# A change to a kernel

A Trainium2 kernel in Tile for eight cores. Each change is traced through the code before it is run; then its result is given, and at the end why.

## The inputs

From the reference program:

~~~python
kernel_name = 'mk_xattn_ffn_d1_seqx_r8_a7a450'
~~~

The reference program's inputs, by name, type and shape, before any split over the cores:

~~~text
x: bfloat16 [16, 128, 256]
ctx_1024: bfloat16 [16, 128, 128]
L0_xattn_Wq: bfloat16 [256, 2048]
L0_xattn_Wk: bfloat16 [128, 2048]
L0_xattn_Wv: bfloat16 [128, 2048]
L0_xattn_Wo: bfloat16 [2048, 256]
L0_xattn_gq: bfloat16 [128]
L0_xattn_gk: bfloat16 [128]
L0_ffn_w_gate: bfloat16 [1024, 256]
L0_ffn_w_up: bfloat16 [1024, 256]
L0_ffn_w_down: bfloat16 [256, 1024]
L0_ffn_ln_weight: bfloat16 [1024]
~~~

## The kernel

This version passes the check below.

~~~python
from contextlib import nullcontext
import concourse.bass as bass
import concourse.tile as tile
from concourse import mybir
from concourse.masks import make_identity
BF = mybir.dt.bfloat16
F32 = mybir.dt.float32
I8 = mybir.dt.int8
ALU = mybir.AluOpType
ACT = mybir.ActivationFunctionType
AX = mybir.AxisListType
ALL = ("core_a", "core_b", "hbm")
GROUPS = [list(range(8))]
MAGIC = 12582912.0
WARM = 0
def input_shard_spec():
    return {
        "x": (ALL, None, None),
        "ctx_1024": (ALL, None, None),
        "L0_xattn_Wv": (None, ALL),
        "L0_xattn_Wo": (ALL, None),
        "L0_ffn_w_gate": (ALL, None),
        "L0_ffn_w_up": (ALL, None),
        "L0_ffn_w_down": (None, ALL),
    }
def bc(ap, n):
    return ap.unsqueeze(2).broadcast_to([ap.shape[0], ap.shape[1], n])
def run(*gens):
    gens = list(gens)
    while gens:
        for gen in list(gens):
            try:
                next(gen)
            except StopIteration:
                gens.remove(gen)
def kernel(tc, ins, outs):
    nc = tc.nc
    v, s, t, g = nc.vector, nc.scalar, nc.tensor, nc.gpsimd
    x, ctx = ins["x"], ins["ctx_1024"]
    Wq, Wk, Wv, Wo = (ins["L0_xattn_" + n] for n in ("Wq", "Wk", "Wv", "Wo"))
    wg, wu, wd, lnw = (ins["L0_ffn_" + n] for n in ("w_gate", "w_up", "w_down", "ln_weight"))
    out = outs[0]
    with tc.sbuf_pool(name="c", bufs=1) as c, tc.sbuf_pool(name="w", bufs=4) as w, \
            tc.psum_pool(name="pp", bufs=6) as pp, tc.psum_pool(name="pt", bufs=1) as pt, \
            tc.psum_pool(name="po", bufs=1) as po:
        x_sb = c.tile([128, 2, 256], BF, name="x_sb")
        ctx_sb = c.tile([128, 2, 128], BF, name="ctx_sb")
        wg_sb = c.tile([128, 256], BF, name="wg_sb")
        wu_sb = c.tile([128, 256], BF, name="wu_sb")
        wd_sb = c.tile([128, 2, 128], BF, name="wd_sb")
        wv_sb = c.tile([128, 256], BF, name="wv_sb")
        wo_sb = c.tile([128, 2, 256], BF, name="wo_sb")
        wk_sb = c.tile([128, 2048], BF, name="wk_sb")
        wq_sb = c.tile([128, 2, 2048], BF, name="wq_sb")
        lnw_sb = c.tile([128, 1024], BF, name="lnw_sb")
        gqk_b = c.tile([128, 2], BF, name="gqk_b")
        wq_v = Wq[:, :].rearrange("(a p) i -> p a i", p=128)
        nc.sync.dma_start(out=x_sb[:], in_=x[:, :, :].rearrange("b p d -> p b d"))
        nc.scalar.dma_start(out=ctx_sb[:], in_=ctx[:, :, :].rearrange("b p d -> p b d"))
        nc.sync.dma_start(out=wk_sb[:, :512], in_=Wk[:, :512])
        nc.scalar.dma_start(out=wq_sb[:, :, 0:512], in_=wq_v[:, :, 0:512])
        nc.sync.dma_start(out=wk_sb[:, 512:], in_=Wk[:, 512:])
        nc.scalar.dma_start(out=wq_sb[:, :, 512:1024], in_=wq_v[:, :, 512:1024])
        s.preload_act_table_set("natural_log_exp_and_others")
        nc.sync.dma_start(out=wg_sb[:], in_=wg[:, :])
        nc.sync.dma_start(out=wu_sb[:], in_=wu[:, :])
        nc.sync.dma_start(out=wd_sb[:], in_=wd[:, :].rearrange("(a p) i -> p a i", p=128))
        nc.sync.dma_start(out=gqk_b[:, 0:1], in_=ins["L0_xattn_gq"][:].unsqueeze(1))
        nc.sync.dma_start(out=gqk_b[:, 1:2], in_=ins["L0_xattn_gk"][:].unsqueeze(1))
        nc.sync.dma_start(out=wq_sb[:, :, 1024:], in_=wq_v[:, :, 1024:])
        nc.sync.dma_start(out=wv_sb[:], in_=Wv[:, :])
        nc.sync.dma_start(out=wo_sb[:], in_=Wo[:, :].rearrange("(a p) i -> p a i", p=128))
        nc.sync.dma_start(out=lnw_sb[:], in_=lnw[:].unsqueeze(0).broadcast_to([128, 1024]))
        warm = c.tile([128, 512], BF, name="warm")
        v.memset(warm[:], 0.0)
        ident = c.tile([128, 128], BF, name="ident")
        make_identity(nc, ident[:])
        ones_b = c.tile([128, 1], BF, name="ones_b")
        v.memset(ones_b[:], 1.0)
        ones_f = c.tile([128, 128], F32, name="ones_f")
        v.memset(ones_f[:], 1.0)
        mhalf = c.tile([128, 1], F32, name="mhalf")
        v.memset(mhalf[:], -0.5)
        half = c.tile([128, 1], F32, name="half")
        v.memset(half[:], 0.5)
        e5 = c.tile([128, 1], F32, name="e5")
        v.memset(e5[:], 1e-5)
        e5d = c.tile([128, 1], F32, name="e5d")
        v.memset(e5d[:], 128e-5)
        magic = c.tile([128, 1], F32, name="magic")
        v.memset(magic[:], MAGIC)
        wsum = c.tile([128, 4], F32, name="wsum")
        v.memset(wsum[:], 0.0)
        wsum_all = c.tile([128, 8, 4], F32, name="wsum_all")
        n_all = c.tile([128, 8, 512], BF, name="n_all")
        w_all = c.tile([128, 8, 768], BF, name="w_all")
        every = [c.tile([128, 8, 256], BF, name=f"every{b}") for b in range(2)]
        wmean = c.tile([128, 4], F32, name="wmean")
        wsc = c.tile([128, 4], F32, name="wsc")
        winv = c.tile([128, 4], F32, name="winv")
        gqk = c.tile([128, 1], F32, name="gqk")
        ctxT = c.tile([128, 2, 128], BF, name="ctxT")
        hT = c.tile([128, 2, 256], BF, name="hT")
        rqk = c.tile([128, 4, 2, 2, 4], F32, name="rqk")
        eT = c.tile([128, 2, 16, 128], BF, name="eT")
        knT = c.tile([128, 2, 16, 128], BF, name="knT")
        qnT = c.tile([128, 2, 16, 128], BF, name="qnT")
        uT = c.tile([128, 2, 16, 128], BF, name="uT")
        x2 = c.tile([128, 2, 256], F32, name="x2")
        fin = c.tile([128, 2, 256], BF, name="fin")
        wps = pp.tile([128, 512], F32, name="u")
        for i in range(8):
            t.matmul(wps[:], lhsT=warm[:, :128], rhs=warm[:], start=True, stop=True)
        with tc.collective(replica_groups=GROUPS, sems=5,
                           shared_outs=[wsum_all[:], n_all[:], w_all[:], every[0][:], every[1][:]]) as cc:
            def gather(i, dst, src):
                cc.remote_dma_broadcast_einops(dst, src, remote_sem=cc.sems[i], repeat="R p f -> S p R f")
            marks = {}
            def head():
                cT_ps = pp.tile([128, 2, 128], BF, name="u")
                for b in range(2):
                    t.transpose(cT_ps[:, b, :], ctx_sb[:, b, :], ident[:])
                v.tensor_copy(out=ctxT[:], in_=cT_ps[:])
                yield
                mv = c.tile([128, 2, 2], F32, name="mv0")
                for b in range(2):
                    st = w.tile([128, 6], F32, name="st")
                    v.bn_stats(out=st[:], in_=x_sb[:, b, :])
                    v.bn_aggr(out=mv[:, b, :], in_=st[:])
                rs = c.tile([128, 2], F32, name="rs0")
                s.activation(out=rs[:], in_=mv[:, :, 1], func=ACT.Ln, bias=e5[:])
                s.activation(out=rs[:], in_=rs[:], func=ACT.Exp, scale=-0.5)
                yield
                for b in range(2):
                    h = w.tile([128, 256], BF, name="h")
                    v.tensor_scalar(out=h[:], in0=x_sb[:, b, :], scalar1=mv[:, b, 0:1], scalar2=rs[:, b:b + 1],
                                    op0=ALU.subtract, op1=ALU.mult)
                    h_ps = pp.tile([128, 2, 128], BF, name="u")
                    for k in range(2):
                        t.transpose(h_ps[:, k, :], h[:, k * 128:(k + 1) * 128], ident[:])
                    last = v.tensor_copy(out=hT[:, :, b * 128:(b + 1) * 128], in_=h_ps[:])
                marks["hT"] = last
                yield
            def weights():
                with tc.issue_after(marks["hT"].ins):
                    v.tensor_reduce(out=wsum[:, 0:1], in_=wg_sb[:], axis=AX.X, op=ALU.add, apply_absolute_value=True)
                    v.tensor_reduce(out=wsum[:, 1:2], in_=wu_sb[:], axis=AX.X, op=ALU.add, apply_absolute_value=True)
                    v.tensor_reduce(out=wsum[:, 2:3], in_=wd_sb[:], axis=AX.XY, op=ALU.add, apply_absolute_value=True)
                    v.scalar_tensor_tensor(out=gqk[:], in0=gqk_b[:, 0:1], scalar=128.0 ** 0.5, in1=gqk_b[:, 1:2], op0=ALU.mult, op1=ALU.mult)
                gather(0, wsum_all[:], wsum[:])
                yield
                wvT_ps = pp.tile([128, 2, 128], BF, name="u")
                for j in range(2):
                    t.transpose(wvT_ps[:, j, :], wv_sb[:, j * 128:(j + 1) * 128], ident[:])
                wvT = c.tile([128, 2, 128], BF, name="wvT")
                v.tensor_copy(out=wvT[:], in_=wvT_ps[:])
                n_ps = pp.tile([128, 2, 256], F32, name="u")
                for j in range(2):
                    t.matmul(n_ps[:, j, :], lhsT=wvT[:, j, :], rhs=wo_sb[:, j, :], start=True, stop=True)
                n_sb = c.tile([128, 512], BF, name="n_sb")
                s.copy(out=n_sb[:], in_=n_ps[:].rearrange("p a b -> p (a b)"))
                gather(1, n_all[:], n_sb[:])
                yield
                yield
                cc.wait_inc(cc.sems[0], 16, acquire=[wsum_all[:]])
                wred = c.tile([128, 4], F32, name="wred")
                v.tensor_reduce(out=wred[:], in_=wsum_all[:].rearrange("p r f -> p f r"), axis=AX.X, op=ALU.add)
                wt_ps = pp.tile([128, 4], F32, name="u")
                t.matmul(wt_ps[:], lhsT=ones_f[:], rhs=wred[:], start=True, stop=True)
                v.tensor_scalar(out=wmean[:], in0=wt_ps[:], scalar1=1.0 / (1024 * 256), scalar2=1e-5, op0=ALU.mult, op1=ALU.max)
                v.reciprocal(out=winv[:], in_=wmean[:])
                g.tensor_scalar(out=wsc[:, 0:2], in0=wmean[:, 0:2], scalar1=1.0 / 127, scalar2=None, op0=ALU.mult)
                g.tensor_scalar(out=wsc[:, 2:4], in0=wmean[:, 1:3], scalar1=1.0 / 127, scalar2=None, op0=ALU.mult)
                g.tensor_scalar(out=wsc[:, 2:3], in0=wsc[:, 2:3], scalar1=1.0 / 32, scalar2=None, op0=ALU.mult)
                yield
                tern = c.tile([128, 3, 256], BF, name="tern")
                for i, src in enumerate((wg_sb[:], wu_sb[:], wd_sb[:].rearrange("p a b -> p (a b)"))):
                    f1 = w.tile([128, 256], F32, name="f1")
                    s.activation(out=f1[:], in_=src, func=ACT.Identity, scale=winv[:, i:i + 1], bias=magic[:])
                    v.tensor_scalar(out=tern[:, i, :], in0=f1[:], scalar1=MAGIC, scalar2=1.0, op0=ALU.subtract, op1=ALU.min)
                yield
                tT_ps = pp.tile([128, 6, 128], BF, name="u")
                for i in range(6):
                    t.transpose(tT_ps[:, i, :], tern[:, i // 2, (i % 2) * 128:(i % 2) * 128 + 128], ident[:])
                ternT = c.tile([128, 768], BF, name="ternT")
                v.tensor_scalar(out=ternT[:], in0=tT_ps[:].rearrange("p a b -> p (a b)"), scalar1=-1.0, scalar2=None, op0=ALU.max)
                gather(2, w_all[:], ternT[:])
                yield
                cc.wait_inc(cc.sems[1], 16, acquire=[n_all[:]])
                cc.wait_inc(cc.sems[2], 16, acquire=[w_all[:]])
            def norms(gr):
                ssp = pt.tile([128, 2, 2, 4], F32, name="t")
                for is_q in (0, 1):
                    for j2 in range(2):
                        kp = pp.tile([128, 2, 256], F32, name="u")
                        for j in range(2):
                            hh = gr * 4 + j2 * 2 + j
                            if is_q:
                                for k in range(2):
                                    t.matmul(kp[:, j, :], lhsT=wq_sb[:, k, hh * 128:(hh + 1) * 128], rhs=hT[:, k, :],
                                             start=k == 0, stop=k == 1)
                            else:
                                t.matmul(kp[:, j, :], lhsT=wk_sb[:, hh * 128:(hh + 1) * 128],
                                         rhs=ctxT[:].rearrange("p b k -> p (b k)"), start=True, stop=True)
                        k2 = w.tile([128, 2, 256], BF, name="k2")
                        s.activation(out=k2[:], in_=kp[:], func=ACT.Square)
                        for j in range(2):
                            for b in range(2):
                                jj = j2 * 2 + j
                                t.matmul(ssp[:, is_q, b, jj:jj + 1], lhsT=k2[:, j, b * 128:(b + 1) * 128],
                                         rhs=ones_b[:], start=True, stop=True)
                    yield
                r = rqk[:, gr, :, :, :].rearrange("p a b j -> p (a b j)")
                s.activation(out=r, in_=ssp[:].rearrange("p a b j -> p (a b j)"), func=ACT.Ln, bias=e5d[:])
                s.activation(out=r, in_=r, func=ACT.Exp, scale=-0.5)
                yield
            kq = {}
            def s1(b, gr):
                cols = slice(gr * 512, (gr + 1) * 512)
                for is_q in (0, 1):
                    kp = pp.tile([128, 4, 128], F32, name="u")
                    if is_q:
                        for k in range(2):
                            t.matmul(kp[:], lhsT=hT[:, k, b * 128:(b + 1) * 128], rhs=wq_sb[:, k, cols], start=k == 0, stop=k == 1)
                    else:
                        t.matmul(kp[:], lhsT=ctxT[:, b, :], rhs=wk_sb[:, cols], start=True, stop=True)
                    kn = w.tile([128, 4, 128], BF, name=f"kn{is_q}")
                    v.tensor_tensor(out=kn[:], in0=kp[:], in1=bc(rqk[:, gr, is_q, b, :], 128), op=ALU.mult)
                    kq[b, gr, is_q] = kn
            def s2(b, gr):
                hs = slice(gr * 4, gr * 4 + 4)
                for is_q in (0, 1):
                    kn = kq[b, gr, is_q]
                    kt = pp.tile([128, 4, 128], BF, name="u")
                    for j in range(4):
                        t.transpose(kt[:, j, :], kn[:, j, :], ident[:])
                    if is_q:
                        s.copy(out=qnT[:, b, hs, :], in_=kt[:])
                    elif b:
                        s.mul(out=knT[:, b, hs, :], in_=kt[:], mul=gqk[:])
                    else:
                        v.tensor_scalar(out=knT[:, b, hs, :], in0=kt[:], scalar1=gqk[:], scalar2=None, op0=ALU.mult)
            def s3(b, gr):
                h0 = gr * 4
                sc = pp.tile([128, 4, 128], F32, name="u")
                for j in range(4):
                    t.matmul(sc[:, j, :], lhsT=qnT[:, b, h0 + j, :], rhs=knT[:, b, h0 + j, :], start=True, stop=True)
                nmx = w.tile([128, 4], BF, name="nmx")
                v.tensor_reduce(out=nmx[:], in_=sc[:], axis=AX.X, op=ALU.max, negate=True)
                kq[b, gr, "m"] = nmx
            def s4(b, gr):
                h0 = gr * 4
                nmx = kq[b, gr, "m"]
                sT = pp.tile([128, 4, 128], F32, name="u")
                for j in range(4):
                    t.matmul(sT[:, j, :], lhsT=knT[:, b, h0 + j, :], rhs=qnT[:, b, h0 + j, :], start=True, stop=False)
                    t.matmul(sT[:, j, :], lhsT=nmx[:, j:j + 1].broadcast_to([128, 128]), rhs=ident[:], start=False, stop=True)
                e = s.activation(out=eT[:, b, h0:h0 + 4, :], in_=sT[:], func=ACT.Exp)
                if (b, gr) == (1, 3):
                    with tc.issue_after(e.ins):
                        s.preload_act_table_set("silu_and_others")
            def s5(b, gr):
                h0 = gr * 4
                up = pp.tile([128, 4, 128], F32, name="u")
                dn = pt.tile([128, 4], F32, name="t")
                for j in range(4):
                    t.matmul(dn[:, j:j + 1], lhsT=eT[:, b, h0 + j, :], rhs=ones_b[:], start=True, stop=True)
                    t.matmul(up[:, j, :], lhsT=eT[:, b, h0 + j, :], rhs=ctx_sb[:, b, :], start=True, stop=True)
                rd = w.tile([128, 4], F32, name="rd")
                v.reciprocal(out=rd[:], in_=dn[:])
                un = w.tile([128, 4, 128], BF, name="un")
                v.tensor_tensor(out=un[:], in0=up[:], in1=bc(rd[:], 128), op=ALU.mult)
                kq[b, gr, "u"] = un
            def s6(b, gr):
                h0 = gr * 4
                un = kq[b, gr, "u"]
                ut = pp.tile([128, 4, 128], BF, name="u")
                for j in range(4):
                    t.transpose(ut[:, j, :], un[:, j, :], ident[:])
                s.copy(out=uT[:, b, h0:h0 + 4, :], in_=ut[:])
            def s7(b, gr):
                if gr == 0:
                    kq[b, "o"] = po.tile([128, 256], F32, name="o")
                op = kq[b, "o"]
                for hh in range(gr * 4, gr * 4 + 4):
                    t.matmul(op[:], lhsT=uT[:, b, hh, :], rhs=n_all[:, hh // 2, (hh % 2) * 256:(hh % 2) * 256 + 256],
                             start=hh == 0, stop=hh == 15)
            def pipe():
                chunks = [(b, gr) for b in range(2) for gr in range(4)]
                stages = [s1, s2, s3, s4, s5, s6, s7]
                for it in range(len(chunks) + len(stages) - 1):
                    for k in range(len(stages) - 1, -1, -1):
                        if 0 <= it - k < len(chunks):
                            stages[k](*chunks[it - k])
                            yield
                    if it < 3:
                        yield from norms(it + 1)
                    yield "it"
            def warm_after(inst, n):
                for _ in range(n):
                    m = t.matmul(kq["warm"][:], lhsT=ident[:], rhs=warm[:], start=True, stop=True)
                    tc.add_manual_dep(m.ins, inst.ins.name, mybir.DependencyInfo(mybir.DependencyClass.Sync, mybir.DependencyReason.DATA),
                                      reason="warm")
            def ffn(b):
                op = kq[b, "o"]
                nw = WARM if b else 0
                if b:
                    kq["warm"] = pt.tile([128, 512], F32, name="t")
                i = v.tensor_tensor(out=x2[:, b, :], in0=op[:], in1=x_sb[:, b, :], op=ALU.add)
                warm_after(i, nw)
                yield
                st = w.tile([128, 6], F32, name="st")
                mv = w.tile([128, 2], F32, name="mv")
                v.bn_stats(out=st[:], in_=x2[:, b, :])
                v.bn_aggr(out=mv[:], in_=st[:])
                rs = w.tile([128, 1], F32, name="rs")
                va = w.tile([128, 1], F32, name="va")
                sd = w.tile([128, 1], F32, name="sd")
                g.tensor_scalar(out=va[:], in0=mv[:, 1:2], scalar1=1e-5, scalar2=None, op0=ALU.add)
                g.tensor_tensor(out=sd[:], in0=va[:], in1=half[:], op=ALU.pow)
                xc = w.tile([128, 256], F32, name="xc")
                i = v.tensor_scalar(out=xc[:], in0=x2[:, b, :], scalar1=mv[:, 0:1], scalar2=None, op0=ALU.subtract)
                warm_after(i, nw)
                am = w.tile([128, 1], F32, name="am")
                v.tensor_reduce(out=am[:], in_=xc[:], axis=AX.X, op=ALU.max, apply_absolute_value=True)
                yield
                v.tensor_scalar(out=am[:], in0=sd[:], scalar1=1e-5, scalar2=am[:], op0=ALU.mult, op1=ALU.max)
                sq = w.tile([128, 1], F32, name="sq")
                v.reciprocal(out=sq[:], in_=am[:])
                f2 = w.tile([128, 256], I8, name="f2")
                xq = w.tile([128, 256], BF, name="xq")
                i = v.tensor_scalar(out=f2[:], in0=xc[:], scalar1=sq[:], scalar2=127.0, op0=ALU.mult, op1=ALU.mult)
                warm_after(i, nw)
                v.tensor_copy(out=xq[:], in_=f2[:])
                xq_ps = pp.tile([128, 2, 128], BF, name="u")
                for k in range(2):
                    t.transpose(xq_ps[:, k, :], xq[:, k * 128:(k + 1) * 128], ident[:])
                xqT = w.tile([128, 2, 128], BF, name="xqT")
                v.tensor_copy(out=xqT[:], in_=xq_ps[:])
                g.tensor_tensor(out=rs[:], in0=va[:], in1=mhalf[:], op=ALU.pow)
                cg = w.tile([128, 4], F32, name="cg")
                g.tensor_scalar(out=cg[:], in0=wsc[:], scalar1=am[:], scalar2=rs[:], op0=ALU.mult, op1=ALU.mult)
                yield
                th = w.tile([128, 1024], F32, name="th")
                p = w.tile([128, 1024], BF, name="p")
                p2 = w.tile([128, 1024], BF, name="p2")
                pw = w.tile([128, 1024], BF, name="pw")
                ss = w.tile([128, 2], F32, name="ssp")
                am2 = w.tile([128, 2], F32, name="am2")
                hv = [slice(0, 512), slice(512, 1024)]
                GU = {}
                for n in range(2):
                    for P, off in (("G", 0), ("U", 256)):
                        ps_ = GU[P, n] = pp.tile([128, 512], F32, name="u")
                        for k in range(2):
                            t.matmul(ps_[:], lhsT=xqT[:, k, :],
                                     rhs=w_all[:, n * 4:n * 4 + 4, off + k * 128:off + k * 128 + 128], start=k == 0, stop=k == 1)
                    s.activation(out=th[:, hv[n]], in_=GU["G", n][:], func=ACT.Silu, scale=cg[:, 0:1])
                    yield
                ce = w.tile([128, 1], F32, name="ce")
                v.reciprocal(out=ce[:], in_=cg[:, 1:2])
                for n in range(2):
                    i = v.tensor_tensor(out=p[:, hv[n]], in0=th[:, hv[n]], in1=GU["U", n][:], op=ALU.mult)
                    warm_after(i, nw)
                    s.activation(out=p2[:, hv[n]], in_=p[:, hv[n]], func=ACT.Square, scale=cg[:, 2:3], accum_out=ss[:, n:n + 1])
                    v.tensor_tensor(out=pw[:, hv[n]], in0=p[:, hv[n]], in1=lnw_sb[:, hv[n]], op=ALU.mult)
                    yield
                for n in range(2):
                    i = v.tensor_reduce(out=am2[:, n:n + 1], in_=pw[:, hv[n]], axis=AX.X, op=ALU.max, apply_absolute_value=True)
                    warm_after(i, nw)
                yield
                ms = w.tile([128, 1], F32, name="ms")
                s2 = w.tile([128, 1], F32, name="s2")
                g.tensor_scalar(out=ms[:], in0=ss[:, 0:1], scalar1=ss[:, 1:2], scalar2=1e-6, op0=ALU.add, op1=ALU.add)
                g.tensor_tensor(out=s2[:], in0=ms[:], in1=half[:], op=ALU.pow)
                g.tensor_scalar(out=s2[:], in0=s2[:], scalar1=ce[:], scalar2=1e-5, op0=ALU.mult, op1=ALU.mult)
                m1 = w.tile([128, 1], F32, name="m1")
                v.scalar_tensor_tensor(out=m1[:], in0=am2[:, 0:1], scalar=am2[:, 1:2], in1=s2[:], op0=ALU.max, op1=ALU.max)
                qs = w.tile([128, 1], F32, name="qs")
                v.reciprocal(out=qs[:], in_=m1[:])
                dq = w.tile([128, 1], F32, name="dq")
                g.tensor_tensor(out=dq[:], in0=ms[:], in1=mhalf[:], op=ALU.pow)
                g.tensor_scalar(out=dq[:], in0=dq[:], scalar1=cg[:, 1:2], scalar2=wsc[:, 3:4], op0=ALU.mult, op1=ALU.mult)
                g.tensor_tensor(out=dq[:], in0=dq[:], in1=m1[:], op=ALU.mult)
                yield
                f3 = w.tile([128, 1024], I8, name="f3")
                hq = w.tile([128, 1024], BF, name="hq")
                hqT = w.tile([128, 8, 128], BF, name="hqT")
                y = pp.tile([128, 256], F32, name="u")
                for n in range(2):
                    i = v.tensor_scalar(out=f3[:, hv[n]], in0=pw[:, hv[n]], scalar1=qs[:], scalar2=127.0, op0=ALU.mult, op1=ALU.mult)
                    warm_after(i, nw)
                    if n:
                        v.tensor_copy(out=hq[:, hv[n]], in_=f3[:, hv[n]])
                    else:
                        s.copy(out=hq[:, hv[n]], in_=f3[:, hv[n]])
                    hq_ps = pp.tile([128, 4, 128], BF, name="u")
                    for i in range(4):
                        t.transpose(hq_ps[:, i, :], hq[:, n * 512 + i * 128:n * 512 + (i + 1) * 128], ident[:])
                    v.tensor_copy(out=hqT[:, n * 4:n * 4 + 4, :], in_=hq_ps[:])
                    yield
                for i in range(8):
                    t.matmul(y[:], lhsT=hqT[:, i, :], rhs=w_all[:, i, 512:768], start=i == 0, stop=i == 7)
                v.scalar_tensor_tensor(out=fin[:, b, :], in0=y[:], scalar=dq[:], in1=x2[:, b, :], op0=ALU.mult, op1=ALU.add)
                gather(3 + b, every[b][:], fin[:, b, :])
                yield
            def store(b):
                cc.wait_inc(cc.sems[3 + b], 16, acquire=[every[b][:]])
                nc.sync.dma_start(out=out[:, :, :].rearrange("(r b) p d -> p r b d", r=8)[:, :, b, :], in_=every[b][:])
            def steps(gen, n):
                for _ in range(n):
                    next(gen, None)
                    yield
            fw, f0 = weights(), ffn(0)
            run(head())
            run(norms(0), steps(fw, 2))
            p = pipe()
            for it in range(14):
                with tc.high_priority() if it >= 9 else nullcontext():
                    for m in p:
                        if m == "it":
                            break
                if 1 <= it:
                    next(fw, None)
                if it >= 10:
                    next(f0, None)
            with tc.high_priority():
                for m in p:
                    pass
            run(f0, ffn(1))
            store(0)
            store(1)
~~~

## The check

Each version is built for the chip and then run in the instruction-level simulator with its race detector on. The run must end, and the outputs must be finite and agree with the reference within bounds. A version can fail by a data race, a semaphore race, a deadlock, NaN or inf, wrong values, a read of memory that it has not written, or a refusal by the build. The simulator fills memory that was never written with NaN and refuses most reads of bytes that still belong to an earlier tile. Tile gives a tile its slot at its first write; tiles of one tag take their slots in the order in which the code first writes them, while other ready work may be reordered; a deadlock over slots is found when the kernel is built.

## Change 1, to the kernel above

~~~diff
--- before.py
+++ after.py
@@ -77,6 +77,8 @@
         make_identity(nc, ident[:])
         ones_b = c.tile([128, 1], BF, name="ones_b")
         v.memset(ones_b[:], 1.0)
+        ones_bb = c.tile([128, 128], BF, name="ones_bb")
+        v.memset(ones_bb[:], 1.0)
         ones_f = c.tile([128, 128], F32, name="ones_f")
         v.memset(ones_f[:], 1.0)
         mhalf = c.tile([128, 1], F32, name="mhalf")
@@ -101,7 +103,6 @@
         gqk = c.tile([128, 1], F32, name="gqk")
         ctxT = c.tile([128, 2, 128], BF, name="ctxT")
         hT = c.tile([128, 2, 256], BF, name="hT")
-        rqk = c.tile([128, 4, 2, 2, 4], F32, name="rqk")
         eT = c.tile([128, 2, 16, 128], BF, name="eT")
         knT = c.tile([128, 2, 16, 128], BF, name="knT")
         qnT = c.tile([128, 2, 16, 128], BF, name="qnT")
@@ -184,62 +185,38 @@
                     t.transpose(tT_ps[:, i, :], tern[:, i // 2, (i % 2) * 128:(i % 2) * 128 + 128], ident[:])
                 ternT = c.tile([128, 768], BF, name="ternT")
                 v.tensor_scalar(out=ternT[:], in0=tT_ps[:].rearrange("p a b -> p (a b)"), scalar1=-1.0, scalar2=None, op0=ALU.max)
+                cc.wait_inc(cc.sems[1], 16, acquire=[n_all[:]])
                 gather(2, w_all[:], ternT[:])
                 yield
-                cc.wait_inc(cc.sems[1], 16, acquire=[n_all[:]])
                 cc.wait_inc(cc.sems[2], 16, acquire=[w_all[:]])
-            def norms(gr):
-                ssp = pt.tile([128, 2, 2, 4], F32, name="t")
-                for is_q in (0, 1):
-                    for j2 in range(2):
-                        kp = pp.tile([128, 2, 256], F32, name="u")
-                        for j in range(2):
-                            hh = gr * 4 + j2 * 2 + j
-                            if is_q:
-                                for k in range(2):
-                                    t.matmul(kp[:, j, :], lhsT=wq_sb[:, k, hh * 128:(hh + 1) * 128], rhs=hT[:, k, :],
-                                             start=k == 0, stop=k == 1)
-                            else:
-                                t.matmul(kp[:, j, :], lhsT=wk_sb[:, hh * 128:(hh + 1) * 128],
-                                         rhs=ctxT[:].rearrange("p b k -> p (b k)"), start=True, stop=True)
-                        k2 = w.tile([128, 2, 256], BF, name="k2")
-                        s.activation(out=k2[:], in_=kp[:], func=ACT.Square)
-                        for j in range(2):
-                            for b in range(2):
-                                jj = j2 * 2 + j
-                                t.matmul(ssp[:, is_q, b, jj:jj + 1], lhsT=k2[:, j, b * 128:(b + 1) * 128],
-                                         rhs=ones_b[:], start=True, stop=True)
-                    yield
-                r = rqk[:, gr, :, :, :].rearrange("p a b j -> p (a b j)")
-                s.activation(out=r, in_=ssp[:].rearrange("p a b j -> p (a b j)"), func=ACT.Ln, bias=e5d[:])
-                s.activation(out=r, in_=r, func=ACT.Exp, scale=-0.5)
-                yield
             kq = {}
             def s1(b, gr):
-                cols = slice(gr * 512, (gr + 1) * 512)
                 for is_q in (0, 1):
                     kp = pp.tile([128, 4, 128], F32, name="u")
-                    if is_q:
-                        for k in range(2):
-                            t.matmul(kp[:], lhsT=hT[:, k, b * 128:(b + 1) * 128], rhs=wq_sb[:, k, cols], start=k == 0, stop=k == 1)
-                    else:
-                        t.matmul(kp[:], lhsT=ctxT[:, b, :], rhs=wk_sb[:, cols], start=True, stop=True)
-                    kn = w.tile([128, 4, 128], BF, name=f"kn{is_q}")
-                    v.tensor_tensor(out=kn[:], in0=kp[:], in1=bc(rqk[:, gr, is_q, b, :], 128), op=ALU.mult)
-                    kq[b, gr, is_q] = kn
+                    for j in range(4):
+                        cols = slice((gr * 4 + j) * 128, (gr * 4 + j + 1) * 128)
+                        if is_q:
+                            for k in range(2):
+                                t.matmul(kp[:, j, :], lhsT=wq_sb[:, k, cols], rhs=hT[:, k, b * 128:(b + 1) * 128],
+                                         start=k == 0, stop=k == 1)
+                        else:
+                            t.matmul(kp[:, j, :], lhsT=wk_sb[:, cols], rhs=ctxT[:, b, :], start=True, stop=True)
+                    k2 = w.tile([128, 4, 128], BF, name="k2")
+                    s.activation(out=k2[:], in_=kp[:], func=ACT.Square)
+                    kq[b, gr, is_q] = kp, k2
             def s2(b, gr):
                 hs = slice(gr * 4, gr * 4 + 4)
                 for is_q in (0, 1):
-                    kn = kq[b, gr, is_q]
-                    kt = pp.tile([128, 4, 128], BF, name="u")
-                    for j in range(4):
-                        t.transpose(kt[:, j, :], kn[:, j, :], ident[:])
+                    kp, k2 = kq[b, gr, is_q]
+                    sp = pp.tile([128, 4, 128], F32, name="u")
+                    t.matmul(sp[:], lhsT=ones_bb[:], rhs=k2[:], start=True, stop=True)
+                    r = w.tile([128, 4, 128], F32, name="r")
+                    s.activation(out=r[:], in_=sp[:], func=ACT.Ln, bias=e5d[:])
+                    s.activation(out=r[:], in_=r[:], func=ACT.Exp, scale=-0.5)
                     if is_q:
-                        s.copy(out=qnT[:, b, hs, :], in_=kt[:])
-                    elif b:
-                        s.mul(out=knT[:, b, hs, :], in_=kt[:], mul=gqk[:])
+                        v.tensor_tensor(out=qnT[:, b, hs, :], in0=kp[:], in1=r[:], op=ALU.mult)
                     else:
-                        v.tensor_scalar(out=knT[:, b, hs, :], in0=kt[:], scalar1=gqk[:], scalar2=None, op0=ALU.mult)
+                        v.scalar_tensor_tensor(out=knT[:, b, hs, :], in0=kp[:], scalar=gqk[:], in1=r[:], op0=ALU.mult, op1=ALU.mult)
             def s3(b, gr):
                 h0 = gr * 4
                 sc = pp.tile([128, 4, 128], F32, name="u")
@@ -277,7 +254,7 @@
                 ut = pp.tile([128, 4, 128], BF, name="u")
                 for j in range(4):
                     t.transpose(ut[:, j, :], un[:, j, :], ident[:])
-                s.copy(out=uT[:, b, h0:h0 + 4, :], in_=ut[:])
+                v.tensor_copy(out=uT[:, b, h0:h0 + 4, :], in_=ut[:])
             def s7(b, gr):
                 if gr == 0:
                     kq[b, "o"] = po.tile([128, 256], F32, name="o")
@@ -293,8 +270,6 @@
                         if 0 <= it - k < len(chunks):
                             stages[k](*chunks[it - k])
                             yield
-                    if it < 3:
-                        yield from norms(it + 1)
                     yield "it"
             def warm_after(inst, n):
                 for _ in range(n):
@@ -413,14 +388,14 @@
                     yield
             fw, f0 = weights(), ffn(0)
             run(head())
-            run(norms(0), steps(fw, 2))
             p = pipe()
             for it in range(14):
                 with tc.high_priority() if it >= 9 else nullcontext():
                     for m in p:
                         if m == "it":
                             break
-                if 1 <= it:
+                next(fw, None)
+                if it == 0:
                     next(fw, None)
                 if it >= 10:
                     next(f0, None)
~~~

### Trace

1. Hunks in order.
 - Setup adds `ones_bb`, [128,128] BF, memset to 1.0.
 - Setup drops `rqk`.
 - `weights` moves the `cc.sems[1]` wait ahead of `gather(2, ...)`.
 - `norms` goes, and with it its "u" tiles and its `ssp` tile of tag "t".
 - `s1` now writes transposed projections into `kp` (tag "u") and squares into `k2` (w pool, [128,4,128] BF); both pass to `s2` through `kq`.
 - `s2` adds `sp` (tag "u") and `r` (w pool, F32), and writes `qnT` and `knT` directly from `kp`.
 - `s6` evacuates on Vector rather than Scalar.
 - `pipe` and the driver lose the `norms` calls; `fw` is advanced twice at it=0 and once per later trip.

2. Layout of `kp`. For K, `lhsT=wk_sb[:, cols]` is [128 d, 128 head dims] and `rhs=ctxT[:, b, :]` is [128 d, 128 keys]. The skill page on TensorE gives `lhsT.T @ rhs`, so `kp[:, j, :]` is [head dim, key], the layout that the old transposes left in `knT`. For gr=0, j=0 cols is 0:128; for gr=3, j=3 it is 1920:2048, inside 2048. Q gets `wq_sb[:, k, cols]` against `hT[:, k, b*128:(b+1)*128]`, giving [head dim, query]. Layouts agree with the unchanged `s3` and `s4`.

3. Accumulation flags in `kp`. Four column groups share one 2 KiB bank (512 fp32). Does the `start` of j=1 spoil j=0? For Q, j=0 finishes k=0 and k=1 before j=1 starts; clearing bits leaves data, and no matmul returns to j=0. The groups are sequential on TensorE, so nothing is lost. `sp` is one matmul of 512 columns with start and stop.

4. Norm arithmetic. `ones_bb` as lhsT sums `k2` over all 128 partitions, which are the head dims, and gives that sum on every partition. So `sp[p, j, key]` is the sum of squares for that key. `r = exp(-0.5*ln(sum + e5d))` uses 128e-5 as `norms` did. The factor 128**0.5 stays in `gqk`, which is per head dim and a per-partition scalar on head-dim partitions: correct axis. One bf16 rounding remains where K had two. Ln takes a positive number, so no NaN arises here.

5. Operands. `v.tensor_tensor(out=qnT[...], in0=kp[:], in1=r[:])` has one PSUM tensor and one SBUF tensor; the K form adds the SBUF scalar `gqk`. Only one tensor input is in PSUM, outputs are bf16 in SBUF, and all start at partition 0. `v.tensor_copy` of `ut` reads bf16 PSUM. These are legal.

6. Who writes `gqk` before `s2`? Trip it=0 runs only `s1(0,0)`. Then `next(fw, None)` twice runs the reductions, the `gqk` instruction and gathers 0 and 1. `s2(0,0)` comes in it=1. `marks["hT"]` is set by `run(head())` before that. So the write precedes the read in code.

7. Pace of `fw`. Old: two advances before the pipe, then advances 3 to 7 at it=1 to 5. New: two at it=0, 3 at it=1, 4 at it=2 (`wait_inc` sems[0]), 5 at it=3, 6 at it=4 (gather 2), 7 at it=5 (sems[2]). `n_all` is first read by `s7(0,0)` at it=6, `w_all` by `ffn(0)` after it=10. Both waits come first.

8. Moved wait. Could core A waiting for gather 1 before sending gather 2 make a cycle across cores? Gather 1 is issued in advance 2 on every core and its data depend only on `wv_sb`, `wo_sb` and `ident`, not on gather 2. All cores send it before they wait. sems[0], [1], [2] remain one per gather, each waited on once for 16, so no increment of another gather can satisfy the wait.

9. Slots of tag "u", six banks. `kp` of K and Q are now held from `s1` in trip n to `s2` in trip n+1. Take it=7: held kp0, kp1; then ut, up, sT, sc, sp0, sp1, then two new kp. Can sp0 find a slot? Six others were first written before it: kp0, kp1, ut, up, sT, sc. kp0 and kp1 cannot be released until r exists, which needs sp. But ut is released by its Vector copy, up by the `un` multiply, sT by the Exp, sc by the max reduction. None of these needs sp0. sp0 takes one of those.

10. Does slot choice follow a fixed rotation? Under strict rotation sp0 of it=7 would be the seventh tile and demand kp0's bank, whose last reader needs `r` from sp0: a cycle. Slot allocation in Tile is from a free pool, with a wait where none is free, so an earlier release of ut serves. With two held and at least four turning over, the order of first writes can go on. sp1 then finds another freed bank, and the new kp pair comes after `s2` in code order.

11. Other users of "u" while two kp are held: at it=0 wvT_ps and n_ps, at it=2 wt_ps, at it=4 tT_ps; each has a reader in the same advance. In f0 at it=13 the last `s1` is long past (it=7, `s2` at it=8), so the four GU tiles meet no held kp. The pt pool now serves only `dn` during the pipe, with a reader in `s5`.

12. w pool. `k2` has four slots: two held plus two new, and `s2` precedes `s1` in a trip. `r` needs one at a time. In bytes: kn0 and kn1 were 4×1024 each, 8192 gone; `r` adds 4×2048 = 8192. `k2` stays at 1024 each. `rqk` was 256 bytes, `ones_bb` is 256. Net zero.

13. Bank conflicts. Scalar's Square and Vector's multiply both read `kp`. The Vector read needs `r`, which needs `sp`, which needs `k2`, which the Square writes. That chain orders them. Refilling a bank waits for the release of its tile.

14. Activation tables. Ln and Exp in `s2` end at it=8; the silu preload is tied after the Exp of (1,3) at it=10, which depends on those values. Square and Ln still run under the natural_log_exp set.

15. Weighing. No fault follows from the printed lines. The riskiest access is the `kp` bank held across a trip while six more tiles of the tag are written; it closes because ut, up, sT and sc are released by readers that need neither sp nor `r`. A deadlock there would need rotating slots. The forecast is that the build completes and values agree.

Verdict before the run: it passes the check (chance of passing: 77 in 100).

### Result

The version passed the check.

## Why change 1 passed

A near version failed with a data race:

~~~text
concourse.bass_interp.WorkerRaceCondition: Worker process crashed during simulation: 1 (exit code 1), 2 (exit code 1), 3 (exit code 1), 4 (exit code 1), 5 (exit code 1), 6 (exit code 1), 7 (exit code 1), 8 (exit code 1)
Worker 1 raised bass_rust.RaceCondition: Multi-core race on n_all_162: prior op issued by core 0, current op issued by core 0 (detected on core 0)
READ(n_all_162) without proper synchronization with prior op WRITE(n_all_162) that updates collective_1_88 to 6, but this READ only waited on collective_1_88 >= 0.
[cut]
~~~

From that version to this one:

~~~diff
--- before.py
+++ after.py
@@ -186,7 +186,7 @@
                 ternT = c.tile([128, 768], BF, name="ternT")
                 v.tensor_scalar(out=ternT[:], in0=tT_ps[:].rearrange("p a b -> p (a b)"), scalar1=-1.0, scalar2=None, op0=ALU.max)
+                cc.wait_inc(cc.sems[1], 16, acquire=[n_all[:]])
                 gather(2, w_all[:], ternT[:])
                 yield
-                cc.wait_inc(cc.sems[1], 16, acquire=[n_all[:]])
                 cc.wait_inc(cc.sems[2], 16, acquire=[w_all[:]])
             kq = {}
@@ -396,4 +396,6 @@
                             break
                 next(fw, None)
+                if it == 0:
+                    next(fw, None)
                 if it >= 10:
                     next(f0, None)
~~~

The place most easily broken is the first read of `n_all`, in `s7(0,0)`. `stages` runs `s7` on chunk 0 at it=6. A later read waits for the gather only if `cc.wait_inc(cc.sems[1], 16, acquire=[n_all[:]])` is already announced: the call declares, executes nothing, and binds this core's later accesses of the buffer (settled fact; the message agrees).

`weights` has seven segments. In the near version `next(fw, None)` runs once per trip, so segment 7, which held that line, came at it=6, after that trip's pipe stages had issued `s7(0,0)`. Hence the message: the READ of `n_all` "only waited on collective_1_88 >= 0", against the WRITE that "updates collective_1_88 to 6". That the READ is the matmul of `s7(0,0)` is likely; the message names only the buffer.

This version moves the line into segment 6, and `if it == 0: next(fw, None)` brings segment 6 to it=4. Either edit alone would announce it at it=5, before it=6 (not run). The old kernel was protected by `steps(fw, 2)` before the pipe, which put segment 7 at it=5.

On a chip. No chip run of this version is shown, and a pass in the simulator leaves that open.

The trace in hindsight. Step 7 decided it: its trips (6 at it=4, 7 at it=5, first read at it=6) recount correctly.

Step 8 is false where it says "All cores send it before they wait" and pictures a core "waiting for gather 1 before sending gather 2": `cc.wait_inc` executes nothing by default, so gather 2 is not held by it. Its conclusion of no cycle stands.

Step 11 says "the four GU tiles" at "f0 at it=13"; that advance yields after n=0, so two are written there and two in `run(f0, ffn(1))`. No held `kp` either way.

The result settles steps 9 and 10 for this build: no slot cycle over "u".

To carry over. When removing code that also advanced a generator holding `cc.wait_inc`, recount the trip in which each announcement is made and compare it with the first read of the acquired buffer; the announcement must come earlier in code order.
